# A change to a kernel

A Trainium2 kernel in raw Bass. Each change is traced through the code before it is run; then its result is given, and at the end why.

## The inputs

From the reference program:

~~~python
kernel_name = 'mk_adj_preln_d4_adj_r2_8af697'
~~~

The reference program's inputs, by name, type and shape:

~~~text
x: float32 [128, 64, 384]
adj: float32 [128, 64, 64]
L0_gnn_Wq: float32 [384, 384]
L0_gnn_Wk: float32 [384, 384]
L0_gnn_Wv: float32 [384, 384]
L0_gnn_bv: float32 [384]
L0_gnn_Wo: float32 [384, 384]
L0_gnn_bo: float32 [384]
L1_gnn_W_left: float32 [2, 384, 384]
L1_gnn_W_right: float32 [2, 384, 384]
L1_gnn_W_lin: float32 [2, 384, 384]
L1_gnn_b_lin: float32 [2, 384]
L1_gnn_ln_a: float32 [2, 384]
L1_gnn_ln_b: float32 [2, 384]
L2_gnn_Wl: float32 [2, 384, 384]
L2_gnn_bl: float32 [2, 384]
L2_gnn_Ws: float32 [2, 384, 384]
L2_gnn_bs: float32 [2, 384]
L2_gnn_Wr: float32 [2, 384, 384]
L2_gnn_br: float32 [2, 384]
L2_gnn_ln_w: float32 [2, 384]
L2_gnn_ln_b: float32 [2, 384]
L3_gnn_Wq: float32 [384, 384]
L3_gnn_bq: float32 [384]
L3_gnn_Wk: float32 [384, 384]
L3_gnn_bk: float32 [384]
L3_gnn_Wv: float32 [384, 384]
L3_gnn_bv: float32 [384]
L3_gnn_beta: float32 []
~~~

## The kernel

This version passes the check below. Parts that the changes do not touch are left out, as marked.

~~~python
from collections import namedtuple
from contextlib import ExitStack
import concourse.bass as bass
from concourse import mybir
F32 = mybir.dt.float32
F32R = mybir.dt.float32r
ALU = mybir.AluOpType
ACT = mybir.ActivationFunctionType
AX = mybir.AxisListType
P = 128
GRAPHS, NODES, D = 128, 64, 384
KC = D // P
ROWS = GRAPHS * NODES
TILES = 4
COLS = TILES * P
GROUPS = ROWS // COLS
HEADS, HD = 12, 32
PAIRS = HEADS // 2
HPC = P // HD
LN_EPS = 1e-5
SLOTS = 6
BIG = 9.0e15
def load_weights(sp, raw, weights, loaded):
    for s, w in enumerate(weights):
        sp.dma_start(raw[:, s], w.rearrange("(c p) n -> p c n", p=P)).then_inc(loaded, 16)
def split_matmul(nc, out, lhs, rhs, chunks=KC):
    n, last = 3 * chunks, None
    for c in range(chunks):
        for k, (a, b) in enumerate(((0, 0), (0, 1), (1, 0))):
            m = 3 * c + k
            last = nc.tensor.matmul(out, lhs[a](c), rhs[b](c), start=(m == 0), stop=(m == n - 1))
    return last
class Steps:
    def __init__(self, engine, sem, per):
        self.engine, self.sem, self.per, self.n, self.base = engine, sem, per, 0, 0
    def mark(self, instruction):
        instruction.then_inc(self.sem, 1)
        self.n += 1
        return self.n
    def catch_up(self, n=None):
        self.engine.wait_ge(self.sem, self.base + (self.n if n is None else n))
    def done(self, instruction):
        self.mark(instruction)
        self.catch_up()
    def turn(self, i, before):
        if isinstance(i, int) and i == 0 and before == 0:
            self.base = 0
        else:
            self.base = i * self.per + before
        self.n = 0
    def ended(self):
        assert self.n == self.per, (self.n, self.per)
def attention_phase(nc, ctx, name, shared, x_in, adj_rows, x_out, biases, own_weights, next_weights):
    proj = name == "l0"
    scale = float(D) ** -0.5 if proj else float(HD) ** -0.5
    w_hi, w_lo, raw, ident = shared["w_hi"], shared["w_lo"], shared["raw"], shared["ident"]
    n_w = 4 if proj else 3
    def sb(n, shape, dt=F32):
        return ctx.enter_context(nc.sbuf_tensor(f"{name}_{n}", shape, dt))
    def sem(n):
        return ctx.enter_context(nc.semaphore(f"{name}_{n}"))
    xl = sb("xl", [P, TILES, D])
    xr = sb("xr", [P, TILES, D])
    h = sb("h", [P, TILES, D])
    adj = sb("adj", [P, TILES, NODES])
    bias_qk = adj if proj else sb("score_bias", [P, TILES, NODES])
    masked = None if proj else sb("masked", [P, TILES, NODES])
    hT_hi = sb("hT_hi", [P, KC, COLS], F32R)
    hT_lo = sb("hT_lo", [P, KC, COLS], F32R)
    qT = sb("qT", [P, KC, COLS])
    kT = sb("kT", [P, KC, COLS])
    s_b = sb("s_b", [P, TILES, HEADS, NODES])
    s_d = sb("s_d", [P, HEADS, NODES])
    e_x = sb("e_x", [P, HEADS * NODES])
    eT = sb("eT", [P, PAIRS, P])
    vX = sb("vX", [P, TILES, 2, PAIRS, HD + 1])
    o_rows = sb("o_rows", [P, 2, D])
    y_rows = sb("y_rows", [P, 2, D]) if proj else o_rows
    oT_hi = sb("oT_hi", [P, TILES, KC, P], F32R) if proj else None
    oT_lo = sb("oT_lo", [P, TILES, KC, P], F32R) if proj else None
    bv = sb("bv", [P, D])
    out_bias = sb("bo", [P, D]) if proj else bv
    b_q = sb("b_q", [P, KC])
    b_k = sb("b_k", [P, KC])
    beta = sb("beta", [P, 1])
    stats = sb("stats", [P, TILES, 6])
    pause = sb("pause", [P, 1])
    mv = sb("mv", [P, TILES, 2])
    var = sb("var", [P, TILES])
    half = sb("half", [P, TILES])
    rstd = sb("rstd", [P, TILES])
    nbias = sb("nbias", [P, TILES])
    mx = sb("mx", [P, TILES, HEADS])
    mn = sb("mn", [P, TILES, HEADS]) if proj else None
    most = sb("most", [P, HEADS])
    rs = sb("rs", [P, HEADS])
# ... lines 97 to 104 stand in the diff
    w_lo_set = sem("w_lo_set")
    zeroed = sem("zeroed")
    consts = sem("consts")
    xl_in = sem("xl_in")
    adj_in = sem("adj_in")
    xr_in = sem("xr_in")
    xr_set = sem("xr_set")
    bias_set = None if proj else sem("bias_set")
    var_set = sem("var_set")
    rstd_set = sem("rstd_set")
    nbias_set = sem("nbias_set")
    h_set = sem("h_set")
    hT_done = sem("hT_done")
    hT_hi_set = sem("hT_hi_set")
    hT_set = sem("hT_set")
    q_done = sem("q_done")
    k_done = sem("k_done")
    q_set = sem("q_set")
    k_set = sem("k_set")
    s_done = sem("s_done")
    s_read = sem("s_read")
    mx_set = sem("mx_set")
    mn_set = sem("mn_set") if proj else None
    d_set = sem("d_set")
    e_set = sem("e_set")
    eT_done = sem("eT_done")
    eT_set = sem("eT_set")
    v_done = sem("v_done")
    v_set = sem("v_set")
    o_done = sem("o_done")
    o_set = sem("o_set")
    oT_done = sem("oT_done") if proj else None
    oT_hi_set = sem("oT_hi_set") if proj else None
    oT_set = sem("oT_set") if proj else None
    y_done = sem("y_done") if proj else None
    y_read = sem("y_read") if proj else None
    y_set = sem("y_set")
    stored = sem("stored")
    dve_step = sem("dve_step")
    last = GROUPS - 1
    q_bank, k_bank, v_bank = ((1, 1, 0), (0, 0, 1), (1, 1, 1, 1)) if proj else ((0, 0, 0), (1, 1, 1), (0, 1, 0, 1))
    def rows(ap, i):
        return ap[bass.ds(i * COLS, COLS), :].rearrange("(t p) n -> p t n", p=P)
    def tile_rows(ap, i, t):
        return ap[bass.ds(i * COLS + t * P, P), :]
    def turns(engine, turn):
        turn(0, True, True, True)
        with engine.Fori(1, last - 1) as i:
            turn(i, False, True, True)
        turn(last - 1, False, True, False)
        turn(last, False, False, False)
    block = ctx.enter_context(nc.Block())
    @block.sync
    def _(sp):
        sp.dma_start(xl[:], rows(x_in, 0)).then_inc(xl_in, 16)
        load_weights(sp, raw, own_weights, shared["w_loaded"])
        n_consts = 0
        for dst, src in biases(bv, out_bias, b_q, b_k, beta):
            sp.dma_start(dst, src).then_inc(consts, 16)
            n_consts += 1
        assert n_consts == (2 if proj else 4)
        sp.dma_start(adj[:], rows(adj_rows, 0)).then_inc(adj_in, 16)
        sp.wait_ge(h_set, TILES)
        sp.dma_start(xl[:], rows(x_in, 1)).then_inc(xl_in, 16)
        for t in range(TILES):
            if t:
                sp.wait_ge(xr_in, 16 * t)
            sp.dma_start(xr[:, t, :], tile_rows(x_in, 0, t)).then_inc(xr_in, 16)
        sp.wait_ge(w_lo_set, n_w)
        load_weights(sp, raw, next_weights, shared["w_loaded"])
        def count(n):
            if not isinstance(n, int):
                n = sp.snap(n)
                sp.compute_val(n)
            return n
        def store(i, t, reload):
            stores = count(i * (16 * TILES) + 16 * (t + 1))
            loads = count(i * (16 * TILES) + 16 * (TILES + t))
            sp.wait_ge(y_set, i * TILES + t + 1)
            sp.dma_start(tile_rows(x_out, i, t), xr[:, t, :]).then_inc(stored, 16)
# ... lines 185 to 189 left out
        def turn(i, opening, ahead, further):
# ... lines 191 to 196 left out
            if proj:
# ... lines 198 to 200 left out
                if ahead:
                    sp.wait_ge(s_read, i * TILES + TILES)
# ... lines 203 to 213 left out
    def _(pool):
# ... lines 215 to 219 left out
        def less_maximum(i, t):
# ... lines 221 to 223 left out
            nc.gpsimd.tensor_tensor(s_d[:], s_b[:, t],
                                    mx[:, t, :].rearrange("p (h n) -> p h n", n=1).broadcast_to([P, HEADS, NODES]),
                                    ALU.subtract).then_inc(d_set, 1)
        def residual(i, t):
            pool.wait_ge(xr_in, i * (16 * TILES) + 16 * (t + 1))
            nc.gpsimd.tensor_tensor(xr[:, t, :], xr[:, t, :], out_bias[:], ALU.add).then_inc(xr_set, 1)
        def result(i, t):
            pool.wait_ge(xr_set, i * TILES + t + 1)
            pool.wait_ge(y_read if proj else o_set, i * TILES + t + 1)
            nc.gpsimd.tensor_tensor(xr[:, t, :], xr[:, t, :], y_rows[:, t % 2, :], ALU.add).then_inc(y_set, 1)
# ... lines 234 to 274 left out
    def _(act):
# ... lines 276 to 279 left out
        def normalise(i, tiles=range(TILES)):
            act.wait_ge(nbias_set, i + 1)
            for t in tiles:
                nc.scalar.activation(h[:, t, :], xl[:, t, :], ACT.Relu, bias=nbias[:, t:t + 1],
# ... lines 284 to 291 left out
        def keys(i, c):
# ... lines 293 to 295 left out
            else:
                nc.scalar.activation(kT[:, c, :], psW[k_bank[c]][:], ACT.Identity, bias=b_k[:, c:c + 1])\
# ... lines 298 to 378 left out
            eT_copy(i, 1)
            exponentials(i, 2)
            if ahead:
                keys(i + 1, 0)
            eT_copy(i, 2)
            exponentials(i, 3)
            if ahead:
                keys(i + 1, 1)
            if further:
                normalise(i + 2, (0, 1))
            eT_copy(i, 3)
            if ahead:
                keys(i + 1, 2)
            if further:
                normalise(i + 2, (2, 3))
            if ahead:
                values(i + 1, 0)
                values(i + 1, 1)
        if not proj:
            weights((0, 1))
        normalise(0)
        for t in range(TILES):
            hT_parts(0, t)
        weights(range(0 if proj else 2, n_w))
        normalise(1)
        act.wait_ge(consts, 32 if proj else 64)
        if proj:
            queries(0, 0)
            keys(0, 0)
            queries(0, 1)
            keys(0, 1)
            keys(0, 2)
            queries(0, 2)
        else:
            for c in range(KC):
                keys(0, c)
            values(0, 0)
            values(0, 1)
        turns(act, projected_turn if proj else plain_turn)
    @block.vector
    def _(dve):
        step = Steps(dve, dve_step, 0)
        def weights(slots):
            for s in slots:
                dve.wait_ge(w_hi_set, s + 1)
                nc.vector.tensor_tensor(w_lo[:, s], raw[:, s], w_hi[:, s].bitcast(F32), ALU.subtract)\
                  .then_inc(w_lo_set, 1)
        def statistics(i):
            dve.wait_ge(xl_in, i * 16 + 16)
            for t in range(TILES):
                ins = nc.vector.bn_stats(stats[:, t, :], xl[:, t, :])
            step.done(ins)
            nc.vector.memset(pause[:], 0.0)
            for t in range(TILES):
                ins = nc.vector.bn_aggr(mv[:, t, :], stats[:, t, :])
            step.done(ins)
            nc.vector.tensor_scalar(var[:], mv[:, :, 1], LN_EPS, None, ALU.add).then_inc(var_set, 1)
        def shifts(i):
            dve.wait_ge(rstd_set, i + 1)
            nc.vector.scalar_tensor_tensor(nbias[:], mv[:, :, 0], -1.0, rstd[:], ALU.mult, ALU.mult)\
              .then_inc(nbias_set, 1)
        def hT_parts(i, t):
            dve.wait_ge(hT_hi_set, i * TILES + t + 1)
            cols = slice(t * P, (t + 1) * P)
            nc.vector.tensor_tensor(hT_lo[:, :, cols], psP[:, t % 2, 0:D].rearrange("p (c n) -> p c n", c=KC),
                                    hT_hi[:, :, cols].bitcast(F32), ALU.subtract).then_inc(hT_set, 1)
        def queries(i, c):
            dve.wait_ge(q_done, i * KC + c + 1)
            nc.vector.tensor_scalar(qT[:, c, :], psW[q_bank[c]][:], b_q[:, c:c + 1], scale, ALU.add, ALU.mult)\
              .then_inc(q_set, 1)
        def score_bias(i):
            dve.wait_ge(adj_in, i * 16 + 16)
            step.done(nc.vector.tensor_scalar(masked[:], adj[:], 0.0, -BIG, ALU.is_le, ALU.mult))
            nc.vector.scalar_tensor_tensor(bias_qk[:], adj[:], beta[:], masked[:], ALU.mult, ALU.add)\
              .then_inc(bias_set, 1)
        def add_bias(i, t):
            if t == 0:
                if proj:
                    dve.wait_ge(adj_in, i * 16 + 16)
                else:
                    dve.wait_ge(bias_set, i + 1)
            if not (isinstance(i, int) and i == 0):
# ... lines 461 to 467 stand in the diff
            nc.vector.tensor_reduce(mx[:, t, :], s_b[:, t], axis=AX.X, op=ALU.max).then_inc(mx_set, 1)
        def least(i, t):
            nc.vector.tensor_reduce(mn[:, t, :], s_b[:, t], axis=AX.X, op=ALU.min).then_inc(mn_set, 1)
        def values(i, t):
            dve.wait_ge(v_done, i * TILES + t + 1)
            for g in range(2):
                for b in range(2):
                    part = slice(NODES * b, NODES * (b + 1))
                    src = psW[v_bank[t]][NODES * g:NODES * (g + 1), 0:D].rearrange("p (a b d) -> p a b d", b=2, d=HD)
                    bias = bv[part, :].rearrange("p (a b d) -> p a b d", b=2, d=HD)[:, :, b, :]
                    ins = nc.vector.tensor_tensor(vX[part, t, g, :, 0:HD], src[:, :, b, :], bias, ALU.add)
            ins.then_inc(v_set, 1)
        def row_output(i, t):
            if proj:
                dve.wait_ge(mn_set, i * TILES + t + 1)
                nc.vector.scalar_tensor_tensor(most[:], mn[:, t, :], -1.0, mx[:, t, :], ALU.mult, ALU.max)
            elif not (isinstance(i, int) and i == 0 and t < 2):
                dve.wait_ge(y_set, i * TILES + t - 1)
            dve.wait_ge(o_done, i * TILES + t + 1)
            sums = rs[:].rearrange("p (c r) -> p r c", r=HPC)
            step.done(nc.vector.reciprocal(sums, O_all[:, :, :, HD]))
            if proj:
                step.done(nc.vector.scalar_tensor_tensor(rs[:], most[:], 0.0, rs[:], ALU.not_equal, ALU.mult))
            nc.vector.tensor_tensor(o_rows[:, t % 2, :].rearrange("p (c r d) -> p r c d", c=KC, r=HPC),
                                    O_all[:, :, :, 0:HD],
                                    sums.rearrange("p r (c n) -> p r c n", n=1).broadcast_to([P, HPC, KC, HD]),
                                    ALU.mult).then_inc(o_set, 1)
        def oT_parts(i, t):
            dve.wait_ge(oT_hi_set, i * TILES + t + 1)
            nc.vector.tensor_tensor(oT_lo[:, t], psP[:, t % 2, 0:D].rearrange("p (c n) -> p c n", c=KC),
                                    oT_hi[:, t].bitcast(F32), ALU.subtract).then_inc(oT_set, 1)
        statistics(0)
        if not proj:
            weights((0,))
        shifts(0)
        for t in range(TILES):
            hT_parts(0, t)
        weights(range(0 if proj else 1, 2))
        statistics(1)
        shifts(1)
        weights(range(2, n_w))
        dve.wait_ge(consts, 32 if proj else 64)
        if proj:
            for t in range(TILES - 1):
                values(0, t)
        else:
            score_bias(0)
            for c in range(KC):
# ... lines 516 to 535 stand in the diff
            least(i, 0)
            row_output(i, 0)
            maximum(i, 2)
            maximum(i, 3)
            least(i, 1)
            oT_parts(i, 0)
            row_output(i, 1)
            if further:
                statistics(i + 2)
            if ahead:
                values(i + 1, 0)
            oT_parts(i, 1)
            least(i, 2)
            row_output(i, 2)
            if further:
                shifts(i + 2)
            least(i, 3)
            row_output(i, 3)
            oT_parts(i, 2)
            if ahead:
                values(i + 1, 1)
            oT_parts(i, 3)
# ... lines 558 to 573 stand in the diff
            maximum(i, 3)
            row_output(i, 0)
            if ahead:
                score_bias(i + 1)
                queries(i + 1, 0)
            row_output(i, 1)
            if further:
                statistics(i + 2)
            if ahead:
                queries(i + 1, 1)
            row_output(i, 2)
            if further:
                shifts(i + 2)
            if ahead:
                queries(i + 1, 2)
            row_output(i, 3)
# ... lines 590 to 595 stand in the diff
        pe.wait_ge(shared["ident_set"], 2)
        Q, K, V, O = range(4)
        def wait_apart(sem, n):
            if not isinstance(n, int):
                n = pe.snap(n)
                pe.compute_val(n)
            pe.wait_ge(shared["ident_set"], 2)
            pe.wait_ge(sem, n)
        def w_cols(s, cols):
            return tuple((lambda c, w=w: w[:, s, c, cols]) for w in (w_hi, w_lo))
        def h_cols(cols):
            return tuple((lambda c, x=x: x[:, c, cols]) for x in (hT_hi, hT_lo))
        def transposes(i, t):
            pe.wait_ge(h_set, i * TILES + t + 1)
            for c in range(KC):
                ins = nc.tensor.transpose(psP[:, t % 2, c * P:(c + 1) * P], h[:, t, c * P:(c + 1) * P], ident[:])
            ins.then_inc(hT_done, 1)
        def product(bank, s, c, cols):
            return split_matmul(nc, bank[:, cols], w_cols(s, slice(c * P, (c + 1) * P)), h_cols(cols))
        def queries(i, c):
            product(psW[q_bank[c]], Q, c, slice(0, COLS)).then_inc(q_done, 1)
        def keys(i, c):
            product(psW[k_bank[c]], K, c, slice(0, COLS)).then_inc(k_done, 1)
        def values(i, t):
# ... lines 620 to 631 stand in the diff
            pe.wait_ge(e_set, i * TILES + t + 1)
            for a in range(PAIRS):
                ins = nc.tensor.transpose(P_all[:, a * P:(a + 1) * P], e_x[:, a * P:(a + 1) * P], ident[:])
            ins.then_inc(eT_done, 1)
        def weigh(i, t):
            wait_apart(v_set, i * TILES + t + 1)
            wait_apart(eT_set, i * TILES + t + 1)
            for a in range(PAIRS):
                for b in range(2):
                    c, r = divmod(2 * a + b, HPC)
                    keys_b = slice(NODES * b, NODES * (b + 1))
                    for g in range(2):
                        ins = nc.tensor.matmul(psS[NODES * g:NODES * (g + 1), r, S_end + c * (HD + 1):S_end + (c + 1) * (HD + 1)],
                                               eT[keys_b, a, NODES * g:NODES * (g + 1)], vX[keys_b, t, g, a],
                                               start=True, stop=True)
            ins.then_inc(o_done, 1)
        def out_transposes(i, t):
            pe.wait_ge(o_set, i * TILES + t + 1)
            for c in range(KC):
                ins = nc.tensor.transpose(psP[:, t % 2, c * P:(c + 1) * P], o_rows[:, t % 2, c * P:(c + 1) * P],
                                          ident[:])
            ins.then_inc(oT_done, 1)
        def project(i, t, bank, transposed=None):
            pe.wait_ge(oT_set, i * TILES + (t + 1 if transposed is None else transposed))
            oT = tuple((lambda c, x=x: x[:, t, c, :]) for x in (oT_hi, oT_lo))
# ... lines 657 to 664 stand in the diff
                transposes(n, 1)
            if not opening:
                pe.wait_ge(y_read, i * TILES - 2)
# ... lines 668 to 679 stand in the diff
                transposes(n, 3)
            if not opening:
                pe.wait_ge(y_read, i * TILES - 1)
                project(i - 1, 3, 0)
            wait_apart(s_read, i * TILES + 4)
            weigh(i, 0)
            pe.wait_ge(hT_set if ahead else eT_set, n * TILES + TILES if ahead else i * TILES + 1)
            exp_transposes(i, 1)
            if ahead:
                pe.wait_ge(v_set, i * TILES + 4)
                queries(n, 0)
            wait_apart(o_set, i * TILES + 1)
            weigh(i, 1)
            out_transposes(i, 0)
            if ahead:
                if not opening:
                    pe.wait_ge(y_read, i * TILES)
                keys(n, 0)
            pe.wait_ge(oT_set, i * TILES + 1)
            exp_transposes(i, 2)
            if ahead:
                pe.wait_ge(q_set, n * KC + 1)
                values(n, 0)
            wait_apart(o_set, i * TILES + 2)
            weigh(i, 2)
            out_transposes(i, 1)
            if ahead:
                pe.wait_ge(k_set, n * KC + 1)
            else:
                pe.wait_ge(y_read, i * TILES)
            project(i, 0, 0)
            pe.wait_ge(oT_set, i * TILES + 2)
            exp_transposes(i, 3)
            if ahead:
                pe.wait_ge(v_set, n * TILES + 1)
                queries(n, 1)
            wait_apart(o_set, i * TILES + 3)
            weigh(i, 3)
            out_transposes(i, 2)
            if ahead:
                pe.wait_ge(y_read, i * TILES + 1)
                keys(n, 1)
                pe.wait_ge(q_set, n * KC + 2)
                values(n, 1)
            out_transposes(i, 3)
            if ahead:
                pe.wait_ge(k_set, n * KC + 2)
                queries(n, 2)
                pe.wait_ge(v_set, n * TILES + 2)
                keys(n, 2)
                pe.wait_ge(q_set, n * KC + 3)
                project(i, 1, 0)
# ... lines 732 to 737 stand in the diff
                pe.wait_ge(y_read, i * TILES + 1)
                project(i, 2, 0, transposed=TILES)
                pe.wait_ge(y_read, i * TILES + 2)
                project(i, 3, 1)
# ... lines 742 to 749 stand in the diff
                transposes(n, 1)
            pe.wait_ge(v_set, i * TILES + 1)
# ... lines 752 to 763 stand in the diff
                transposes(n, 3)
                pe.wait_ge(v_set, i * TILES + 3)
                product(psW[q_bank[0]], Q, 0, first_half)
            wait_apart(s_read, i * TILES + 4)
            weigh(i, 0)
            if ahead:
                pe.wait_ge(v_set, i * TILES + 4)
                product(psW[k_bank[0]], K, 0, first_half)
            pe.wait_ge(hT_set if ahead else eT_set, n * TILES + TILES if ahead else i * TILES + 1)
            exp_transposes(i, 1)
            if ahead:
                product(psW[q_bank[0]], Q, 0, second_half).then_inc(q_done, 1)
                product(psW[k_bank[0]], K, 0, second_half).then_inc(k_done, 1)
            wait_apart(o_set, i * TILES + 1)
            weigh(i, 1)
            if ahead:
                pe.wait_ge(q_set, n * KC + 1)
                queries(n, 1)
            pe.wait_ge(eT_set, i * TILES + 2)
            exp_transposes(i, 2)
            if ahead:
                pe.wait_ge(k_set, n * KC + 1)
                keys(n, 1)
            wait_apart(o_set, i * TILES + 2)
            weigh(i, 2)
            if ahead:
                pe.wait_ge(q_set, n * KC + 2)
                queries(n, 2)
            pe.wait_ge(eT_set, i * TILES + 3)
            exp_transposes(i, 3)
            if ahead:
                pe.wait_ge(k_set, n * KC + 2)
                keys(n, 2)
            wait_apart(o_set, i * TILES + 3)
            weigh(i, 3)
            if ahead:
                pe.wait_ge(q_set, n * KC + 3)
                values(n, 0)
# ... lines 802 to 807 stand in the diff
                pe.wait_ge(hT_set, t - 1)
            transposes(0, t)
        pe.wait_ge(hT_set, TILES)
        pe.wait_ge(w_lo_set, Q + 1)
        if proj:
            queries(0, 0)
            pe.wait_ge(w_lo_set, K + 1)
            keys(0, 0)
            pe.wait_ge(q_set, 1)
            queries(0, 1)
            pe.wait_ge(k_set, 1)
            keys(0, 1)
            pe.wait_ge(q_set, 2)
            keys(0, 2)
            pe.wait_ge(k_set, 2)
            queries(0, 2)
            pe.wait_ge(w_lo_set, n_w)
            pe.wait_ge(k_set, 3)
            values(0, 0)
# ... lines 827 to 832 stand in the diff
            values(0, 2)
            turns(pe, projected_turn)
        else:
            queries(0, 0)
            pe.wait_ge(w_lo_set, K + 1)
            keys(0, 0)
            pe.wait_ge(q_set, 1)
            queries(0, 1)
            pe.wait_ge(k_set, 1)
            keys(0, 1)
            pe.wait_ge(q_set, 2)
            queries(0, 2)
            pe.wait_ge(k_set, 2)
            keys(0, 2)
            pe.wait_ge(w_lo_set, n_w)
            pe.wait_ge(q_set, 3)
            values(0, 0)
# ... lines 850 to 855 stand in the diff
    w_hi, w_lo, raw, ident = shared["w_hi"], shared["w_lo"], shared["raw"], shared["ident"]
    n_w = 6
    eps, var_scale = 1e-3, float(D) / (D - 1)
    PAIR = TILES // 2
    def sb(n, shape, dt=F32):
        return ctx.enter_context(nc.sbuf_tensor(f"l1_{n}", shape, dt))
    def ps(n, shape=(P, 512)):
        return ctx.enter_context(nc.psum_tensor(f"l1_{n}", list(shape), F32))
    def sem(n):
        return ctx.enter_context(nc.semaphore(f"l1_{n}"))
    xl = [sb(f"xl{g}", [P, TILES, D]) for g in range(2)]
    xr = [sb(f"xr{g}", [P, TILES, D]) for g in range(2)]
    hT = [(sb(f"hT{b}_hi", [P, KC, COLS], F32R), sb(f"hT{b}_lo", [P, KC, COLS], F32R)) for b in range(2)]
    hT_whole = [sb(f"hT_whole{b}", [P, KC, COLS]) for b in range(2)]
    m = sb("m", [P, 2, KC, COLS])
    rows_of = [sb(f"adj{k}", [P, TILES, NODES]) for k in range(4)]
    cols_of = [sb(f"adjT{k}", [P, TILES, NODES]) for k in range(4)]
    masks = [sb(f"masks{k}", [P, TILES, 2, NODES]) for k in range(4)]
    tri = sb("tri", [P, 2, NODES])
    u_parts = sb("u_parts", [P, TILES, 2, NODES])
    u_sum = sb("u_sum", [P, TILES, NODES])
    e_u = sb("e_u", [P, TILES, NODES])
    delta = sb("delta", [P, TILES, NODES])
    lin = sb("lin", [P, TILES, D + 1])
    act_rows = sb("act_rows", [P, TILES, D])
    b_lin = sb("b_lin", [P, 2, D])
    ln_a, ln_b = (sb(n, [P, D]) for n in ("ln_a", "ln_b"))
    ln_aT, ln_bT = (sb(n, [P, KC]) for n in ("ln_aT", "ln_bT"))
    half = sb("half", [P, 2])
    stats = sb("stats", [P, TILES, 6])
    pause = sb("pause", [P, 1])
    mv = sb("mv", [P, TILES, 2])
    var = sb("var", [P, 2, TILES])
    rstd = sb("rstd", [P, 2, TILES])
    nbias = sb("nbias", [P, 2, TILES])
    c_sum, c_root, c_den, c_scale, c_nb = (sb(n, [P, TILES]) for n in ("c_sum", "c_root", "c_den", "c_scale", "c_nb"))
    c_stats = sb("c_stats", [P, TILES, 6])
    c_mv = sb("c_mv", [P, TILES, 2])
    psW = [ps(f"psW{b}") for b in range(2)]
    psU, psT = ps("psU"), ps("psT")
    psC = ps("psC", (P, TILES, 512))
    w_hi_set = sem("w_hi_set")
    w_lo_set = sem("w_lo_set")
    zeroed = sem("zeroed")
    consts = sem("consts")
    xl_in = [sem(f"xl_in{g}") for g in range(2)]
    adj_in = [sem(f"adj_in{k}") for k in range(4)]
    xr_in = [sem(f"xr_in{g}") for g in range(2)]
    stored = [sem(f"stored{g}") for g in range(2)]
    var_set = sem("var_set")
    rstd_set = sem("rstd_set")
    nbias_set = sem("nbias_set")
    h_set = sem("h_set")
    hT_done = sem("hT_done")
    hT_hi_set = sem("hT_hi_set")
    hT_set = sem("hT_set")
    m_done = sem("m_done")
    m_set = sem("m_set")
    masks_set = sem("masks_set")
    u_done = sem("u_done")
    u_read = sem("u_read")
    u_set = sem("u_set")
    e_set = sem("e_set")
    d_set = sem("d_set")
    lin_done = sem("lin_done")
    lin_set = sem("lin_set")
    c_done = sem("c_done")
    c_var_set = sem("c_var_set")
    c_root_set = sem("c_root_set")
    c_ln_set = sem("c_ln_set")
    rows_set = sem("rows_set")
    affine_set = sem("affine_set")
    y_set = sem("y_set")
    dve_step = sem("dve_step")
    def rows(ap, q):
        return ap[bass.ds(q * COLS, COLS), :].rearrange("(t p) n -> p t n", p=P)
    turns = GROUPS // 2
    last = turns - 1
    block = ctx.enter_context(nc.Block())
    def number(i, k):
# ... lines 936 to 1004 left out
    def _(pool):
# ... lines 1006 to 1035 left out
        def affine(i, k, x):
# ... lines 1037 to 1039 left out
            nc.gpsimd.tensor_tensor(act_rows[:, x, :], act_rows[:, x, :], ln_b[:], ALU.add).then_inc(affine_set, 1)
# ... lines 1041 to 1067 left out
    def _(act):
# ... lines 1069 to 1072 left out
        def normalise(q, tiles=range(TILES)):
            act.wait_ge(nbias_set, 2 * q[0] + q[1] + 1)
            for t in tiles:
                nc.scalar.activation(xl[q[1]][:, t, :], xl[q[1]][:, t, :], ACT.Relu, bias=nbias[:, q[1], t:t + 1],
                                     scale=rstd[:, q[1], t:t + 1]).then_inc(h_set, 1)
        def hT_part(index, b, c, affine):
            act.wait_ge(hT_done, index + 1)
            for part in (hT[b][0], hT_whole[b]):
                if affine:
                    nc.scalar.activation(part[:, c, :], psT[:], ACT.Relu, bias=ln_bT[:, c:c + 1],
# ... lines 1083 to 1091 left out
        def norm_rows(i, k, x):
            act.wait_ge(c_ln_set, 2 * number(i, k) + x // PAIR + 1)
            nc.scalar.activation(act_rows[:, x, :], psC[:, x, 0:D], ACT.Identity, bias=c_nb[:, x:x + 1],
# ... lines 1095 to 1142 left out
    def _(dve):
# ... lines 1144 to 1154 left out
        def variances(g):
# ... lines 1156 to 1160 left out
            nc.vector.tensor_scalar(var[:, g, :], mv[:, :, 1], LN_EPS, None, ALU.add).then_inc(var_set, 1)
# ... lines 1162 to 1169 left out
        def mask_u(i, k):
# ... lines 1171 to 1176 left out
            nc.vector.tensor_tensor(u_sum[:], u_parts[:, :, 0, :], u_parts[:, :, 1, :], ALU.add).then_inc(u_set, 1)
        def lin_copy(i, k, t):
            dve.wait_ge(lin_done, number(i, k) * TILES + t + 1)
            nc.vector.tensor_tensor(lin[:, t, 0:D], psW[t % 2][:, 0:D], b_lin[:, k % 4 // 2, :], ALU.add)\
# ... lines 1181 to 1184 left out
        def context_statistics(i, k, p):
# ... lines 1186 to 1191 left out
            nc.vector.tensor_scalar(c_sum[:, pair], psC[:, pair, D], 1e-10, eps, ALU.add, ALU.mult)
# ... lines 1193 to 1195 left out
        def context_norm(i, k, p):
            dve.wait_ge(c_root_set, 2 * number(i, k) + p + 1)
            pair = slice(PAIR * p, PAIR * (p + 1))
            step.done(nc.vector.scalar_tensor_tensor(c_den[:, pair], c_root[:, pair], var_scale ** 0.5, c_sum[:, pair],
                                                     ALU.mult, ALU.add))
# ... lines 1201 to 1203 left out
        def result(i, k, x):
# ... lines 1205 to 1208 left out
            nc.vector.scalar_tensor_tensor(xr[g][:, x, :], act_rows[:, x, :], 0.0, xr[g][:, x, :], ALU.max, ALU.add)\
# ... lines 1210 to 1257 left out
        before = step.n
# ... lines 1259 to 1276 left out
        def wait_apart(sem, n):
            if not isinstance(n, int):
                n = pe.snap(n)
                pe.compute_val(n)
            pe.wait_ge(shared["ident_set"], 2)
            pe.wait_ge(sem, n)
# ... lines 1283 to 1384 left out
def directed_phase(nc, ctx, shared, x_in, adj, x_out, a, next_weights):
# ... lines 1386 to 1550 left out
    def _(pool):
# ... lines 1552 to 1554 left out
        nc.gpsimd.tensor_tensor(eye[:], ident[:, 0:NODES], ident[:, NODES:P], ALU.add).then_inc(zeroed, 1)
# ... lines 1556 to 1574 left out
        def right_bias(u, t):
            pool.wait_ge(right_read, u.n * TILES + t + 1)
            nc.gpsimd.tensor_tensor(right[:, t, :], right[:, t, :], b_r[:, u.layer, :], ALU.add).then_inc(right_set, 1)
# ... lines 1578 to 1582 left out
        def affine(u, x):
# ... lines 1584 to 1587 left out
            nc.gpsimd.tensor_tensor(out_rows[:, x, :], out_rows[:, x, :], ln_b[:], ALU.add).then_inc(affine_set, 1)
# ... lines 1589 to 1616 left out
    def _(act):
# ... lines 1618 to 1621 left out
        def normalise(q, g, x, tiles=range(TILES)):
            act.wait_ge(nbias_set, q + 1)
            for t in tiles:
                nc.scalar.activation(x[:, t, :], x[:, t, :], ACT.Relu, bias=nbias[:, g, t:t + 1],
                                     scale=rstd[:, g, t:t + 1]).then_inc(h_set, 1)
        def hT_part(index, b, c, affine):
            act.wait_ge(hT_done, index + 1)
            for part in (hT_whole, hT[b][0]):
                if affine:
                    nc.scalar.activation(part[:, c, :], psT[:], ACT.Relu, bias=ln_bT[:, c:c + 1],
# ... lines 1632 to 1640 left out
        def norm_rows(u, x):
            act.wait_ge(c_nb_set, 2 * u.n + x // PAIR + 1)
            nc.scalar.activation(rows_of[u.layer][:, x, :], con[:, x, :], ACT.Identity, bias=c_nb[:, x:x + 1],
# ... lines 1644 to 1679 left out
    def _(dve):
# ... lines 1681 to 1690 left out
        def variances(g):
# ... lines 1692 to 1696 left out
            nc.vector.tensor_scalar(var[:, g, :], mv[:, :, 1], LN_EPS, None, ALU.add).then_inc(var_set, 1)
# ... lines 1698 to 1721 left out
        def row_sums(u):
            nc.vector.tensor_reduce(z_sum[:], e_u[:], axis=AX.X, op=ALU.add)
            dve.wait_ge(delta_set, u.n + 1)
            step.mark(nc.vector.tensor_reduce(d_sum[:], delta[:], axis=AX.X, op=ALU.add))
        def row_factors(u):
            step.catch_up()
            step.done(nc.vector.scalar_tensor_tensor(total[:], z_sum[:], 1e-10, d_sum[:], ALU.mult, ALU.add))
            step.mark(nc.vector.tensor_tensor(squared[:, u.parity, :], total[:], total[:], ALU.mult))
        def row_diagonal(u):
            dve.wait_ge(diag_set, u.n + 1)
            step.mark(nc.vector.tensor_reduce(own[:], delta_diag[:], axis=AX.X, op=ALU.add))
        def left_copy(u, t):
            dve.wait_ge(left_done, u.n * TILES + t + 1)
            nc.vector.tensor_tensor(left[:, t, :], psW[(0, 2, 2, 0)[t]][:, 0:D], b_l[:, u.layer, :], ALU.add)\
              .then_inc(left_set, 1)
        def self_copy(u, x):
            dve.wait_ge(self_done, u.n * TILES + x + 1)
            if x % 2 == 0:
                nc.vector.tensor_tensor(selves[:, 0, :], psW[x][:, 0:D], b_s[:, u.layer, :], ALU.add).then_inc(self_set, 1)
                return
            for b in range(2):
                nodes, other = slice(NODES * b, NODES * (b + 1)), slice(NODES * (1 - b), NODES * (2 - b))
                ins = nc.vector.tensor_tensor(selves[other, 1, :], psW[x][nodes, 0:D], b_s[nodes, u.layer, :], ALU.add)
            ins.then_inc(self_set, 1)
        def context(u, x):
# ... lines 1747 to 1750 left out
            nc.vector.scalar_tensor_tensor(con[:, x, :], selves[:, x % 2, :], own[:, x:x + 1], psC[:, x % PAIR, 0:D],
                                           ALU.mult, ALU.add).then_inc(c_set, 1)
        def context_variance(u, p):
# ... lines 1754 to 1762 left out
            nc.vector.scalar_tensor_tensor(c_var[:, pair], squared[:, u.parity, pair], 1e-12, c_mv[:, pair, 1],
                                           ALU.mult, ALU.add).then_inc(c_var_set, 1)
# ... lines 1765 to 1769 left out
        def result(u, x):
# ... lines 1771 to 1773 left out
            nc.vector.scalar_tensor_tensor(xr[:, x, :], out_rows[:, x, :], 0.0, xr[:, x, :], ALU.max, ALU.add)\
# ... lines 1775 to 1854 left out
    def _(pe):
# ... lines 1856 to 1859 left out
        def wait_apart(sem, n):
            if not isinstance(n, int):
                n = pe.snap(n)
                pe.compute_val(n)
            pe.wait_ge(shared["ident_set"], 2)
            pe.wait_ge(sem, n)
# ... lines 1866 to 1882 left out
        def products(u):
            pe.wait_ge(hT_hi_set, (u.n + 1) * (2 * KC))
            for t in range(TILES):
                for chunk in range(KC):
                    for b in range(2):
                        lo, c = t * P + b * NODES, b ^ t % 2
                        nodes = hT_whole[:, chunk, lo:lo + NODES]
# ... lines 1890 to 2093 left out
~~~

## The check

Each version is built for the chip and then run in the instruction-level simulator with its race detector on. The run must end, and the outputs must be finite and agree with the reference within bounds. A version can fail by a data race, a semaphore race, a deadlock, NaN or inf, wrong values, a read of memory that it has not written, or a refusal by the build. The simulator fills memory that was never written with NaN and refuses most reads of bytes that still belong to an earlier tile. The race detector takes semaphore waits and drains, with what follows from them, as order. Queue order serves between TensorE's matmuls and transposes, except in the row-tile case below; on another engine it does not order a compute instruction's write after an earlier compute instruction's read, whatever the distance. It also counts as data races, when nothing orders them, two engines on one PSUM bank and 32-partition quadrant, reads included; two matmuls from different row tiles of one tiling mode into one bank and quadrant; and two Pool instructions in which different Q7 cores both read or both write the same 16 partitions, the cores being counted from each operand's start partition. A wait on an engine's compute instruction covers its earlier compute instructions. Most reads of SBUF or PSUM bytes last written under another tensor's name are refused, padding included.

## Change 1, to the kernel above

~~~diff
--- before.py
+++ after.py
@@ -97,8 +97,9 @@
     psS = ctx.enter_context(nc.psum_tensor(f"{name}_psS", [P, HPC, 512], F32))
     psP = ctx.enter_context(nc.psum_tensor(f"{name}_psP", [P, 2, 512], F32))
     psW = [ctx.enter_context(nc.psum_tensor(f"{name}_psW{b}", [P, 512], F32)) for b in range(2)]
-    S_end = KC * NODES
-    S_all = psS[:, :, 0:S_end].rearrange("p r (c n) -> p r c n", c=KC)
+    S_cols = KC * NODES
+    S_end = 2 * S_cols
+    S_all = [psS[:, :, x * S_cols:(x + 1) * S_cols].rearrange("p r (c n) -> p r c n", c=KC) for x in range(2)]
     O_all = psS[:, :, S_end:S_end + KC * (HD + 1)].rearrange("p r (c d) -> p r c d", c=KC)
     P_all = psP[:, :, :].rearrange("p a b -> p (a b)")[:, 0:PAIRS * P]
     w_hi_set = sem("w_hi_set")
@@ -461,7 +462,7 @@
                 dve.wait_ge(d_set, (i - 1) * TILES + t + 1)
             dve.wait_ge(s_done, i * TILES + t + 1)
             bias = bias_qk[:, t:t + 1, :].rearrange("p t (u n) -> p t u n", u=1).broadcast_to([P, HPC, KC, NODES])
-            nc.vector.tensor_tensor(s_b[:, t].rearrange("p (c r) n -> p r c n", r=HPC), S_all, bias, ALU.add)\
+            nc.vector.tensor_tensor(s_b[:, t].rearrange("p (c r) n -> p r c n", r=HPC), S_all[t % 2], bias, ALU.add)\
               .then_inc(s_read, 1)
         def maximum(i, t):
             dve.wait_ge(s_read, i * TILES + t + 1)
@@ -516,20 +517,20 @@
                 queries(0, c)
         add_bias(0, 0)
         maximum(0, 0)
+        add_bias(0, 1)
         before = step.n
         step.per = 2 + TILES * 2 if proj else 2 + TILES + 1
         def projected_turn(i, opening, ahead, further):
             step.turn(i, before if ahead else before - 2)
             if not opening:
                 values(i, 2)
-            add_bias(i, 1)
             if ahead:
                 hT_parts(i + 1, 0)
                 hT_parts(i + 1, 1)
             maximum(i, 1)
             add_bias(i, 2)
+            add_bias(i, 3)
             values(i, 3)
-            add_bias(i, 3)
             if ahead:
                 hT_parts(i + 1, 2)
                 hT_parts(i + 1, 3)
@@ -558,16 +559,16 @@
             if ahead:
                 add_bias(i + 1, 0)
                 maximum(i + 1, 0)
+                add_bias(i + 1, 1)
         def plain_turn(i, opening, ahead, further):
             step.turn(i, before if ahead else before - 2)
-            add_bias(i, 1)
             if ahead:
                 hT_parts(i + 1, 0)
                 hT_parts(i + 1, 1)
             maximum(i, 1)
             add_bias(i, 2)
+            add_bias(i, 3)
             maximum(i, 2)
-            add_bias(i, 3)
             if ahead:
                 hT_parts(i + 1, 2)
                 hT_parts(i + 1, 3)
@@ -590,6 +591,7 @@
             if ahead:
                 add_bias(i + 1, 0)
                 maximum(i + 1, 0)
+                add_bias(i + 1, 1)
         turns(dve, projected_turn if proj else plain_turn)
     @block.tensor
     def _(pe):
@@ -620,12 +622,13 @@
             split_matmul(nc, psW[v_bank[t]][:, 0:D], h_cols(slice(t * P, (t + 1) * P)), w_cols(V, slice(0, D)))\
                 .then_inc(v_done, 1)
         def scores(i, t):
+            lo = t % 2 * S_cols
             for c in range(KC):
                 for r in range(HPC):
                     head = slice(HD * r, HD * (r + 1))
                     for g in range(2):
                         nodes = slice(t * P + g * NODES, t * P + (g + 1) * NODES)
-                        ins = nc.tensor.matmul(psS[NODES * g:NODES * (g + 1), r, c * NODES:(c + 1) * NODES],
+                        ins = nc.tensor.matmul(psS[NODES * g:NODES * (g + 1), r, lo + c * NODES:lo + (c + 1) * NODES],
                                                qT[head, c, nodes], kT[head, c, nodes], start=True, stop=True)
             ins.then_inc(s_done, 1)
         def exp_transposes(i, t):
@@ -657,8 +660,6 @@
             split_matmul(nc, psW[bank][:, 0:D], oT, w_cols(O, slice(0, D))).then_inc(y_done, 1)
         def projected_turn(i, opening, ahead, further):
             n = i + 1
-            wait_apart(s_read, i * TILES + 1)
-            scores(i, 1)
             if ahead:
                 pe.wait_ge(hT_set if opening else oT_set, i * TILES + (TILES if opening else 0))
                 transposes(n, 0)
@@ -668,12 +669,11 @@
                 project(i - 1, 2, 0, transposed=TILES)
             wait_apart(s_read, i * TILES + 2)
             scores(i, 2)
+            scores(i, 3)
             pe.wait_ge(hT_set if ahead else oT_set, n * TILES + 2 if ahead else i * TILES)
             exp_transposes(i, 0)
             pe.wait_ge(v_set, i * TILES + 3)
             values(i, 3)
-            wait_apart(s_read, i * TILES + 3)
-            scores(i, 3)
             if ahead:
                 pe.wait_ge(eT_set, i * TILES + 1)
                 transposes(n, 2)
@@ -732,6 +732,7 @@
                 wait_apart(o_set, i * TILES + 4)
                 wait_apart(k_set, n * KC + 3)
                 scores(n, 0)
+                scores(n, 1)
                 values(n, 2)
             else:
                 project(i, 1, 1)
@@ -742,8 +743,6 @@
         def plain_turn(i, opening, ahead, further):
             n = i + 1
             first_half, second_half = slice(0, 2 * P), slice(2 * P, COLS)
-            wait_apart(s_read, i * TILES + 1)
-            scores(i, 1)
             if ahead:
                 pe.wait_ge(hT_set if opening else eT_set, i * TILES + (TILES if opening else 0))
                 transposes(n, 0)
@@ -752,12 +751,11 @@
             values(i, 2)
             wait_apart(s_read, i * TILES + 2)
             scores(i, 2)
+            scores(i, 3)
             pe.wait_ge(hT_set if ahead else eT_set, n * TILES + 2 if ahead else i * TILES)
             exp_transposes(i, 0)
             pe.wait_ge(v_set, i * TILES + 2)
             values(i, 3)
-            wait_apart(s_read, i * TILES + 3)
-            scores(i, 3)
             if ahead:
                 pe.wait_ge(eT_set, i * TILES + 1)
                 transposes(n, 2)
@@ -802,6 +800,7 @@
                 wait_apart(o_set, i * TILES + 4)
                 wait_apart(k_set, n * KC + 3)
                 scores(n, 0)
+                scores(n, 1)
                 values(n, 1)
         for t in range(TILES):
             if t >= 2:
@@ -827,6 +826,7 @@
             pe.wait_ge(zeroed, 2)
             wait_apart(q_set, 3)
             scores(0, 0)
+            scores(0, 1)
             pe.wait_ge(v_set, 1)
             values(0, 1)
             pe.wait_ge(v_set, 2)
@@ -850,6 +850,7 @@
             pe.wait_ge(zeroed, 2)
             wait_apart(k_set, 3)
             scores(0, 0)
+            scores(0, 1)
             values(0, 1)
             turns(pe, plain_turn)
 def bilinear_phase(nc, ctx, shared, x_in, adj, adjT, x_out, a, next_weights):
~~~

### Trace

1. The hunks in order.
- Names: `S_cols` = 3·64 = 192, `S_end` moves from 192 to 384, and `S_all` becomes a list of two views of `psS`, columns 0:192 and 192:384. `O_all` and `weigh` follow `S_end`.
- `add_bias` reads `S_all[t % 2]`.
- DVE prologue and both turns: `add_bias(·, 1)` moves from the head of turn i to the prologue or the tail of turn i-1. `add_bias(i, 3)` moves up beside `add_bias(i, 2)`.
- `scores` writes at offset `lo = t % 2 * S_cols`.
- PE turns: `wait_apart(s_read, i * TILES + 1)` and `wait_apart(s_read, i * TILES + 3)` go, with `scores` 1 and 3 now directly behind 0 and 2.
- PE prologues and tails: `scores(0, 1)` and `scores(n, 1)` follow their t = 0 partners.

2. Space. `psS` is `[P, HPC, 512]` in F32: 2 KiB per r, so one bank for each of r = 0..3. Columns used: S buffer 0 in 0..191, S buffer 1 in 192..383, O in 384..384+3·33-1 = 482. 483 ≤ 512, and no matmul crosses a bank. The total allocation is unchanged. Both S buffers and O for a given r therefore lie in the same bank r; the new buffer is a column range, not a separate bank.

3. Row tiles. `scores` uses `head = slice(HD * r, HD * (r + 1))`, so row tile r writes bank r only, for t = 0 as for t = 1. Could t = 0 and t = 1 conflict inside TensorE? Both writes into bank r come from row tile r, so queue order serves. `weigh` uses 64-row tiles, b = 0 for even r and b = 1 for odd r, again one row tile per bank. It comes after `wait_apart(s_read, i * TILES + 4)`, whose reads follow all scores of the turn.

4. Accumulation bits. Every score matmul has `start=True, stop=True`, as do the `weigh` matmuls. The Trainium skill on PSUM says that a first matmul clears written bits of the whole bank on its quadrants but leaves the data. Nothing in these groups accumulates across matmuls, so buffer 0's finished values survive the writes to buffer 1.

5. Removed waits on PE. Before, `scores(i, 1)` stood behind `s_read ≥ 4i + 1`, that is, after the DVE had finished reading scores 0. `scores(i, 3)` stood behind `s_read ≥ 4i + 3`. Now only `wait_apart(s_read, i * TILES + 2)` before `scores(i, 2)` is left, plus the `+ 4` wait before `weigh`. By column, that is enough: buffer 0 is rewritten by t = 2 after reads 0 and 1, and t = 0 of the next group follows the reads 2 and 3. The open question is the bank.

6. First trip, projected layer l0. PE issues `wait_apart(q_set, 3)`, `scores(0, 0)`, `scores(0, 1)`. The last matmul of `scores(0, 0)` carries `.then_inc(s_done, 1)`, giving `s_done` = 1. The next 24 matmuls, those of `scores(0, 1)`, have no wait in front of them. They write `psS[NODES * g:NODES * (g + 1), r, lo + ...]` with lo = 192, in banks r = 0..3, partitions 0..63 and 64..127, so all four quadrants.

7. The DVE on the same trip. `add_bias(0, 0)` runs `dve.wait_ge(s_done, i * TILES + t + 1)`, which is `s_done ≥ 1`. It then reads `S_all[0]`: all 128 partitions, all four r, columns 0..191. Does anything order this read against `scores(0, 1)`? The wait for 1 covers `scores(0, 0)` and what PE did before it, not the later matmuls. In the other direction, PE waits on `s_read` first at `wait_apart(s_read, 2)` before `scores(0, 2)`, which is after `scores(0, 1)`. Neither side waits for the other.

8. Consequence of step 7. The Trainium skill on PSUM states that TensorE writing and VectorE reading one bank × 32-partition quadrant collide even at disjoint columns. The checker counts two engines there as a data race as well. Bank 0, partitions 0..31 is both written by `scores(0, 1)` and read by `add_bias(0, 0)`, unordered. Disjoint columns do not close this.

9. Middle trip. `scores(i, 2)` then `scores(i, 3)` run with no wait between. `add_bias(i, 2)` waits only `s_done ≥ 4i + 3`, so its read of buffer 0 meets the writes of `scores(i, 3)` in the same banks. The tail pair `scores(n, 0)`, `scores(n, 1)` against `add_bias(i + 1, 0)` repeats it, in both turn functions. In the last trip, without `ahead`, the 2/3 pair remains.

10. Could the program hang before the conflict? The DVE prologue's `add_bias(0, 1)` needs `s_done ≥ 2`, which PE gives before any wait on the DVE's later work. In the turn, `add_bias(i, 3)` now precedes `values(i, 3)`; PE issues `scores(i, 3)` before `values(i, 3)`, so the orders match. At the tail, `add_bias(i + 1, 1)` waits `s_done ≥ 4(i + 1) + 2`, given right after `scores(n, 0)`, and `d_set ≥ 4i + 2`, from Pool work on tile 1 of group i. No cycle shows in the printed lines.

11. The moved write to `s_b[:, 1]`. `add_bias(i + 1, 1)` follows `row_output(i, 3)`, whose `step.done` waits cover the DVE's earlier reads in `least(i, 1)` and `maximum(i, 1)`; Pool's read is covered by `d_set`. The step counts stay as they were, since `add_bias` marks nothing. The `adj` reload waits `s_read` at 4i + 4, so all four readers are still covered.

12. Weighing. Columns, slot reuse and counts hold, and no hang appears. What fails is the bank rule: the second S buffer shares its bank with the first, while the waits that kept PE out during the DVE's read are gone. This is unordered on every schedule from the first pair of l0. The expected result is a data race report of the PSUM bank kind, between `scores(0, 1)` and `add_bias(0, 0)`.

Verdict before the run: it fails with a data race (chance of passing: 3 in 100).

### Result

The version failed with a data race.

~~~text
PsumBankConflict: PSUM bank conflict (core 0): DVE READ(l0_psS) and the earlier PE WRITE(l0_psS) both use PSUM bank 0, partitions 0-31, and nothing orders them: the earlier instruction is PE instruction #188 and engine DVE is only synchronized with PE instructions through #171.
Prior Instruction I-1498 :  PE Matmult out=[dt.float32@l0_psS_set+320:[[2048, 64], [1, 64]]] in=[dt.float32@l0_kT_set+1408:[[1536, 32], [1, 64]], dt.float32@l0_qT_set+1408:[[1536, 32], [1, 64]]] start_tensor_calc=True stop_tensor_calc=True tile_size=(32, 64) tile_position=(0, 0) 
Current Instruction I-851 : DVE TensorTensor wait:S[l0_s_done]>=3 out=[dt.float32@l0_s_b_set+1536:[[3072, 128], [64, 4], [256, 3], [1, 64]]] in=[dt.float32@l0_psS_set:[[2048, 128], [512, 4], [1, 192]], dt.float32@l0_adj_set+128:[[256, 128], [0, 4], [0, 3], [1, 64]]] op=AluOpType.add  update:S[l0_s_read]++1
~~~

## Trying a fix

Step 9 found this fault: PE #188 writes `l0_psS_set+320` and belongs to `scores(0, 3)`, while `add_bias(0, 2)` waits only `s_done` >= 3, hence #171, the last matmul of `scores(0, 2)`. Each bank read must wait for both scores of its pair.

~~~diff
--- before.py
+++ after.py
@@ -461,5 +461,5 @@
             if not (isinstance(i, int) and i == 0):
                 dve.wait_ge(d_set, (i - 1) * TILES + t + 1)
-            dve.wait_ge(s_done, i * TILES + t + 1)
+            dve.wait_ge(s_done, i * TILES + t // 2 * 2 + 2)
             bias = bias_qk[:, t:t + 1, :].rearrange("p t (u n) -> p t u n", u=1).broadcast_to([P, HPC, KC, NODES])
             nc.vector.tensor_tensor(s_b[:, t].rearrange("p (c r) n -> p r c n", r=HPC), S_all[t % 2], bias, ALU.add)\
~~~

Tiles 0 and 1 now wait for 4i + 2, tiles 2 and 3 for 4i + 4, so the bank is read between pairs; the kept `s_read` waits hold back the next pair and `weigh`. PE issues both scores of a pair with no wait between, so the higher counts should close no cycle. Both turn functions use this line. Space and step counts stay. A hidden fault in the moved `s_b` write is the small remaining risk. Chance of passing: 91 in 100.

The patched version passed the check.

The run confirms the cure: an even tile's read now waits for both scores of its pair. It was not run on a chip. Given up is the overlap of that read with the pair's second scores; PE still issues each pair without a wait. At one place the higher count adds no order: in l0 `add_bias(0, 0)` already stood behind `scores(0, 1)` through the DVE's `v_done` waits. No other place needs mending.

## Why change 1 failed

Before the change, `wait_apart(s_read, i * TILES + 3)` held `scores(i, 3)` until the read of tile 2 was over. The rule is the check's, and the Trainium skill's page on PSUM states it too: two engines may not be on one bank and quadrant at once, even at disjoint columns. On a chip an overlap raises `PSUM_COLLISION` and mostly returns wrong data to the reader, by that page; not run.

The trace in hindsight. The forecast of a data race was right. Steps 8 and 9 decided it: the bank rule, and step 9's pair `scores(i, 3)` against `add_bias(i, 2)`, which is the pair reported, at i = 0.

Step 7, "Neither side waits for the other", is false for l0. The DVE runs `values(0, t)` for t = 0..2 before `add_bias(0, 0)`, and their waits reach `v_done` ≥ 3. PE issues `values(0, 1)` and `values(0, 2)` after `scores(0, 1)`, so that read is ordered behind it.

Step 12, "unordered on every schedule from the first pair of l0" and "between `scores(0, 1)` and `add_bias(0, 0)`", falls with it. So does the "unordered" in step 8, which is said of the same two instructions; the bank rule in that step stands. The first exposed pair is tiles 2 and 3 of turn 0.

To carry over. When a second buffer is placed in other columns of a PSUM bank and the waits between writer and reader are dropped, check that each read is ordered behind every matmul that is issued into its quadrants of that bank without a wait for the read, and count waits on other semaphores of the same engine before calling a pair unordered.
